# A change to a kernel

A Trainium2 kernel in Tile for eight cores. Each change is traced through the code before it is run; then its result is given, and at the end why.

## The inputs

From the reference program:

~~~python
kernel_name = 'mk_metaformer_d1_conv_nchw256_r2_1e14a9'
~~~

The reference program's inputs, by name, type and shape, before any split over the cores:

~~~text
x: bfloat16 [32, 128, 56, 56]
L0_conv_w: bfloat16 [128, 128, 3, 3]
L0_conv_b: bfloat16 [128]
L0_conv_gamma: bfloat16 [128]
L0_conv_beta: bfloat16 [128]
L0_ffn_attention_mask: bfloat16 [8, 1, 1, 2048]
L0_ffn_wr: bfloat16 [128, 1]
L0_ffn_br: bfloat16 [1]
L0_ffn_w1: bfloat16 [128, 512]
L0_ffn_b1: bfloat16 [512]
L0_ffn_w2: bfloat16 [512, 128]
L0_ffn_b2: bfloat16 [128]
~~~

## The kernel

This version passes the check below.

~~~python
import concourse.bass as bass
from concourse import mybir
from concourse.libnrt import PhysicalAddress, get_dma_mask_from_physical, logical_to_physical_core_id
BF = mybir.dt.bfloat16
F32 = mybir.dt.float32
I32 = mybir.dt.int32
ET = mybir.EngineType
AF = mybir.ActivationFunctionType
ALU = mybir.AluOpType
AX = mybir.AxisListType
NIMG = 4
HW = 56
N = HW * HW
ROWS = 8
CH = ROWS * HW
NCH = N // CH
TP = 112
NS = CH // TP
KK = N // 2 - 1
J = 16
NITER = 5
CHIP = [list(range(8))]
GROUPS = [(0, 2), (2, 4), (4, 6), (6, 7)]
PIECES = [[(0, 1), (1, 2), (2, 4)], [(0, 2), (2, 4)], [(0, 2), (2, 4)], [(0, 2), (2, 4)]]
def input_shard_spec():
    return {"x": (("core_a", "core_b", "hbm"), None, None, None)}
def rsqrt_seed(V, pool, y, x, tag):
    shp = list(x.shape)
    it = pool.tile(shp, I32, name=f"ni_{tag}")
    xh = pool.tile(shp, F32, name=f"nx_{tag}")
    V.tensor_scalar(it[:], x.bitcast(I32), 1, None, ALU.logical_shift_right)
    V.tensor_scalar(y.bitcast(I32), it[:], -1.0, float(0x5F3759DF), ALU.mult, ALU.add)
    V.tensor_scalar(xh[:], x, -0.5, None, ALU.mult)
    return xh
def rsqrt(V, pool, y, x, tag, steps):
    xh = rsqrt_seed(V, pool, y, x, tag)
    t = pool.tile(list(x.shape), F32, name=f"nt_{tag}")
    for _ in range(steps):
        V.tensor_tensor(t[:], y, y, ALU.mult)
        V.tensor_tensor(t[:], t[:], xh[:], ALU.mult)
        V.scalar_tensor_tensor(y, t[:], 1.5, y, ALU.add, ALU.mult)
def rsqrt_col(V, pool, y, x, tag, steps):
    xh = rsqrt_seed(V, pool, y, x, tag)
    t = pool.tile(list(x.shape), F32, name=f"nt_{tag}")
    for _ in range(steps):
        V.tensor_scalar(t[:], y, y, xh[:], ALU.mult, ALU.mult)
        V.scalar_tensor_tensor(y, t[:], 1.5, y, ALU.add, ALU.mult)
def kernel(tc, ins, outs):
    nc = tc.nc
    V, S, P, T = nc.vector, nc.scalar, nc.gpsimd, nc.tensor
    out = outs[0]
    xv = ins["x"].rearrange("b c h w -> b c (h w)")
    ov = out.rearrange("b c h w -> b c (h w)")
    with tc.sbuf_pool(name="keep", bufs=1) as keep:
        X = [keep.tile([128, N], BF, name=f"X{i}") for i in range(NIMG)]
        C = [keep.tile([128, N], BF, name=f"C{i}") for i in range(NIMG)]
        wraw = keep.tile([128, 128, 9], BF, name="wraw")
        nc.sync.dma_start(out=wraw[:], in_=ins["L0_conv_w"].rearrange("o i a b -> o i (a b)"))
        for a, b in [(0, 4), (4, 7)]:
            nc.scalar.dma_start(out=X[0][:, a * CH:b * CH], in_=xv[0][:, a * CH:b * CH])
        for i in range(1, NIMG):
            nc.sync.dma_start(out=X[i][:], in_=xv[i])
        w1 = keep.tile([128, 512], BF, name="w1")
        nc.sync.dma_start(out=w1[:], in_=ins["L0_ffn_w1"][:, :])
        w2 = keep.tile([128, 4, 128], BF, name="w2")
        nc.sync.dma_start(out=w2[:], in_=ins["L0_ffn_w2"].rearrange("(m p) d -> p m d", p=128))
        vecs = keep.tile([128, 8], BF, name="vecs")
        for k, nm in enumerate(["L0_conv_gamma", "L0_conv_beta", "L0_ffn_b2"]):
            nc.sync.dma_start(out=vecs[:, k:k + 1], in_=ins[nm].rearrange("(p o) -> p o", o=1))
        nc.sync.dma_start(out=vecs[:, 3:4], in_=ins["L0_ffn_wr"][:, :])
        nc.sync.dma_start(out=vecs[:, 4:8], in_=ins["L0_ffn_b1"].rearrange("(m p) -> p m", p=128))
        brb = keep.tile([1, 1], BF, name="brb")
        nc.sync.dma_start(out=brb[:], in_=ins["L0_ffn_br"].rearrange("(p o) -> p o", o=1))
        warm = keep.tile([128, 1], F32, name="warm")
        V.memset(warm[:], 0.0)
        S.activation(warm[:], warm[:], AF.Gelu_apprx_tanh)
        ident = keep.tile([128, 128], BF, name="ident")
        V.memset(ident[:], 1.0)
        P.affine_select(out=ident[:], in_=ident[:], pattern=[[-1, 128]], compare_op=ALU.is_equal, fill=0.0, base=0, channel_multiplier=1)
        cmat = keep.tile([128, 128], BF, name="cmat")
        V.tensor_scalar(cmat[:], ident[:], 1.0 / 128, None, ALU.subtract)
        ones = keep.tile([128, 128], BF, name="ones")
        onesf = keep.tile([128, 128], F32, name="onesf")
        mcol = keep.tile([128, 1], BF, name="mcol")
        m1 = keep.tile([128, 4, 32], F32, name="m1")
        jcol = keep.tile([128, 1], F32, name="jcol")
        vf = keep.tile([128, 8], F32, name="vf")
        wrc = keep.tile([128, NCH, 4, 32], BF, name="wrc")
        rb4 = [keep.tile([TP, NS, 4, 32], BF, name=f"rb4{i}") for i in range(2)]
        sta = keep.tile([128, 8, 2], F32, name="sta")
        smine = keep.tile([128, 2], F32, name="smine")
        stepc = keep.tile([128, NITER], F32, name="stepc")
        jstep = keep.tile([128, NITER], F32, name="jstep")
        lo0 = keep.tile([128, 1], F32, name="lo0")
        brc = keep.tile([128, 1], F32, name="brc")
        alpha = keep.tile([128, 1], F32, name="alpha")
        ag = keep.tile([128, 1], F32, name="ag")
        ha2 = keep.tile([128, 1], F32, name="ha2")
        na2 = keep.tile([128, 1], F32, name="na2")
        gm = keep.tile([128, J], F32, name="gm")
        sc = keep.tile([128, 1], F32, name="sc")
        bi = keep.tile([128, 1], F32, name="bi")
        with tc.sbuf_pool(name="p1", bufs=1) as p1, \
                tc.psum_pool(name="ps1", bufs=2) as ps1:
            pads = [p1.tile([128, HW + 2, HW + 2], BF, name=f"pad{i}") for i in range(NIMG)]
            for pad in pads:
                P.memset(pad[:, 0:HW + 2:HW + 1, :], 0.0)
                P.memset(pad[:, 1:HW + 1, 0:HW + 2:HW + 1], 0.0)
            wsum = p1.tile([128, 9], F32, name="wsum")
            V.tensor_reduce(wsum[:], wraw[:].rearrange("o i t -> o t i"), AX.X, ALU.add)
            V.tensor_scalar(wsum[:], wsum[:], 1.0 / 128, None, ALU.mult)
            wc = p1.tile([128, 9, 128], F32, name="wc")
            wsg = p1.tile([128, 9, 128], BF, name="wsg")
            wT = p1.tile([128, 9, 128], BF, name="wT")
            for a in range(0, 9, 3):
                V.tensor_tensor(wc[:, a:a + 3, :], wraw[:].rearrange("o i t -> o t i")[:, a:a + 3, :],
                                wsum[:, a:a + 3].unsqueeze(2).to_broadcast([128, 3, 128]), ALU.subtract)
                S.activation(wsg[:, a:a + 3, :], wc[:, a:a + 3, :], AF.Sign)
                pt = ps1.tile([128, 3, 128], BF, name="pm")
                for t in range(3):
                    T.transpose(pt[:, t, :], wsg[:, a + t, :], ident[:])
                V.tensor_copy(wT[:, a:a + 3, :], pt[:])
            stats = p1.tile([128, NIMG * NCH, 6], F32, name="stats")
            def center(i):
                for a, b in GROUPS:
                    pm = ps1.tile([128, 2, 512], F32, name="pm")
                    for k in range(a, b):
                        T.matmul(pm[:, k - a, 0:CH], cmat[:], X[i][:, k * CH:(k + 1) * CH], start=True, stop=True)
                    S.activation(pads[i][:, 1 + a * ROWS:1 + b * ROWS, 1:1 + HW].rearrange("p (g r) w -> p g r w", r=ROWS),
                                 pm[:, 0:b - a, 0:CH].rearrange("p g (r w) -> p g r w", w=HW), AF.Sign)
            def conv(i):
                pad = pads[i]
                for a, b in GROUPS:
                    pc = ps1.tile([128, 2, 512], F32, name="pc")
                    for t in range(9):
                        dy, dx = divmod(t, 3)
                        for k in range(a, b):
                            T.matmul(pc[:, k - a, 0:CH].rearrange("p (a b) -> p a b", b=HW), wT[:, t, :],
                                     pad[:, k * ROWS + dy:k * ROWS + dy + ROWS, dx:dx + HW], start=t == 0, stop=t == 8)
                    S.activation(C[i][:, a * CH:b * CH].rearrange("p (g n) -> p g n", n=CH), pc[:, 0:b - a, 0:CH], AF.Identity)
                    for k in range(a, b):
                        V.bn_stats(stats[:, i * NCH + k, :], pc[:, k - a, 0:CH])
            center(0)
            for i in range(NIMG):
                if i + 1 < NIMG:
                    center(i + 1)
                conv(i)
                if i == 0:
                    wa = p1.tile([128, 9, 128], F32, name="wa")
                    S.activation(wa[:], wc[:], AF.Abs)
                    V.tensor_scalar(wa[:], wa[:], 1.0, None, ALU.min, ALU.add, accum_out=alpha[:])
                    V.tensor_scalar(alpha[:], alpha[:], 1.0 / 1152, None, ALU.mult)
                    V.memset(ones[:], 1.0)
                    V.memset(onesf[:], 1.0)
                    V.memset(mcol[:], 1.0 / 128)
                    for r in rb4:
                        V.memset(r[:], 0.0)
                    V.memset(m1[:], 0.0)
                    mv4 = m1[:, :, 0:28].rearrange("p q (r c) -> p q r c", c=NCH)
                    V.memset(m1[:, :, 0:28], 1.0)
                    P.affine_select(out=mv4, in_=mv4, pattern=[[-32, 4], [-NCH, 4], [0, NCH]], compare_op=ALU.is_ge, fill=0.0, base=0, channel_multiplier=1)
                    V.tensor_reduce(jcol[:], mv4[:, :, :, 0], AX.XY, ALU.add)
                    P.affine_select(out=mv4, in_=mv4, pattern=[[32, 4], [NCH, 4], [0, NCH]], compare_op=ALU.is_ge, fill=0.0, base=NCH - 1, channel_multiplier=-1)
                    V.tensor_copy(gm[:].rearrange("p (q r) -> p q r", r=4), mv4[:, :, :, 0])
                    V.memset(wrc[:], 0.0)
                    V.tensor_scalar(ha2[:], alpha[:], alpha[:], 0.5, ALU.mult, ALU.mult)
                    V.tensor_scalar(na2[:], ha2[:], -2.0, None, ALU.mult)
                if i == 1:
                    V.tensor_copy(vf[:], vecs[:])
                    V.tensor_tensor(ag[:], alpha[:], vf[:, 0:1], ALU.mult)
                    for c in range(NCH):
                        V.tensor_copy(wrc[:, c, :, c:c + 3 * NCH + 1:NCH], vecs[:, 3:4].unsqueeze(2).to_broadcast([128, 4, 4]))
                    wr2 = p1.tile([128, 1], F32, name="wr2")
                    V.tensor_tensor(wr2[:], vf[:, 3:4], vf[:, 3:4], ALU.mult)
                    pw = ps1.tile([128, 2], F32, name="pm")
                    T.matmul(pw[:, 0:1], onesf[:], wr2[:], start=True, stop=True)
                    brf = p1.tile([1, 1], F32, name="brf")
                    V.tensor_copy(brf[:], brb[:])
                    T.matmul(pw[:, 1:2], onesf[0:1, :], brf[:], start=True, stop=True)
                    wn = p1.tile([128, 1], F32, name="wn")
                    V.tensor_copy(wn[:], pw[:, 0:1])
                    V.tensor_copy(brc[:], pw[:, 1:2])
                    rad = p1.tile([128, 1], F32, name="rad")
                    rsqrt_col(V, p1, rad[:], wn[:], "r", 3)
                    V.tensor_tensor(rad[:], rad[:], wn[:], ALU.mult)
                    V.tensor_scalar(rad[:], rad[:], 11.5, 1e-20, ALU.mult, ALU.add)
                    for k in range(NITER):
                        V.tensor_scalar(stepc[:, k:k + 1], rad[:], 2.0 / (J + 1) ** (k + 1), None, ALU.mult)
                    V.tensor_scalar(jstep[:], stepc[:], jcol[:], None, ALU.mult)
                    V.tensor_tensor(lo0[:], brc[:], rad[:], ALU.subtract)
            mv = p1.tile([128, 2], F32, name="mv")
            V.bn_aggr(mv[:], stats[:].rearrange("p a b -> p (a b)"))
            V.tensor_scalar(smine[:, 0:1], mv[:, 0:1], 0.125, None, ALU.mult)
            e2 = p1.tile([128, 1], F32, name="e2")
            V.scalar_tensor_tensor(e2[:], mv[:, 0:1], mv[:, 0:1], mv[:, 1:2], ALU.mult, ALU.add)
            V.tensor_scalar(smine[:, 1:2], e2[:], 0.125, None, ALU.mult)
        recv = {}
        for i in range(NIMG):
            for p, (a, b) in enumerate(PIECES[i]):
                w = (GROUPS[b - 1][1] - GROUPS[a][0]) * CH
                if i < 1:
                    recv[i, p] = [keep.tile([128, w], BF, name=f"rv{i}_{p}_{k}") for k in range(7)]
                else:
                    recv[i, p] = [nc.dram_tensor(f"rvd{i}_{p}_{k}", [128, w], BF) for k in range(7)]
        order = list(recv)
        flat = [b[:] for r in recv.values() for b in r]
        pid = nc.sync.partition_id()
        with tc.sbuf_pool(name="p2", bufs=2) as p2, \
                tc.psum_pool(name="ps2", bufs=2) as ps2, \
                tc.collective(replica_groups=CHIP, shared_outs=[sta[:]] + flat, sems=1 + len(recv)) as cc:
            cc.remote_dma_broadcast_einops(sta[:], smine[:], remote_sem=cc.sems[0], repeat="R p f -> S p R f")
            cc.wait_inc(cc.sems[0], 16, acquire=[sta[:]])
            tot = p2.tile([128, 2], F32, name="tot", bufs=1)
            V.tensor_reduce(tot[:], sta[:].rearrange("p r f -> p f r"), AX.X, ALU.add)
            nv = p2.tile([128, 1], F32, name="nv", bufs=1)
            V.scalar_tensor_tensor(nv[:], tot[:, 0:1], tot[:, 0:1], tot[:, 1:2], ALU.mult, ALU.subtract)
            ve0 = p2.tile([128, 1], F32, name="ve0", bufs=1)
            V.tensor_scalar(ve0[:], nv[:], na2[:], 1e-5, ALU.mult, ALU.add)
            it0 = p2.tile([128, 1], I32, name="it0", bufs=1)
            V.tensor_scalar(it0[:], ve0[:].bitcast(I32), 1, None, ALU.logical_shift_right)
            rs = p2.tile([128, 1], F32, name="rs", bufs=1)
            V.tensor_scalar(rs[:].bitcast(I32), it0[:], -1.0, float(0x5F3759DF), ALU.mult, ALU.add)
            xh0 = p2.tile([128, 1], F32, name="xh0", bufs=1)
            V.tensor_scalar(xh0[:], nv[:], ha2[:], -0.5e-5, ALU.mult, ALU.add)
            nm = p2.tile([128, 1], F32, name="nm", bufs=1)
            V.tensor_scalar(nm[:], tot[:, 0:1], -1.0, None, ALU.mult)
            t0 = p2.tile([128, 1], F32, name="t0", bufs=1)
            for _ in range(2):
                V.tensor_scalar(t0[:], rs[:], rs[:], xh0[:], ALU.mult, ALU.mult)
                V.scalar_tensor_tensor(rs[:], t0[:], 1.5, rs[:], ALU.add, ALU.mult)
            V.tensor_tensor(sc[:], rs[:], ag[:], ALU.mult)
            V.scalar_tensor_tensor(bi[:], sc[:], nm[:], vf[:, 1:2], ALU.mult, ALU.add)
            st = [dict() for _ in range(NIMG)]
            def Z(i, g):
                d = st[i]
                if "z" not in d:
                    d["z"] = p2.tile([128, N], BF, name="z")
                z, t = d["z"], C[i]
                a, b = GROUPS[g]
                s = slice(a * CH, b * CH)
                S.activation(z[:, s], C[i][:, s], AF.Relu, bias=bi[:], scale=sc[:])
                (V if i < 2 else P).tensor_tensor(t[:, s], z[:, s], X[i][:, s], ALU.add)
            def E(i, g):
                d = st[i]
                if "tcn" not in d:
                    d["tcn"] = p2.tile([128, N], BF, name="tcn")
                    d["pv"] = ps2.tile([TP, NCH, NS], F32, name="small", bufs=1)
                t, tcn, sq, pv = C[i], d["tcn"], d["z"], d["pv"]
                a, b = GROUPS[g]
                s = slice(a * CH, b * CH)
                pm = ps2.tile([128, 2, 512], F32, name="ph")
                for k in range(a, b):
                    T.matmul(pm[:, k - a, 0:CH], cmat[:], t[:, k * CH:(k + 1) * CH], start=True, stop=True)
                S.activation(tcn[:, s].rearrange("p (g n) -> p g n", n=CH), pm[:, 0:b - a, 0:CH], AF.Identity)
                (V if i == 0 else P).tensor_tensor(sq[:, s], tcn[:, s], tcn[:, s], ALU.mult)
                for k in range(a, b):
                    for c in range(NS):
                        o = k * CH + c * TP
                        T.matmul(pv[:, k, c:c + 1], sq[:, o:o + TP], mcol[:], start=True, stop=True)
            def R(i):
                d = st[i]
                ve = p2.tile([TP, NCH, NS], F32, name="ve")
                V.tensor_scalar(ve[:], d["pv"][:], 1e-5, None, ALU.add)
                rf = p2.tile([TP, NCH, NS], F32, name="rf")
                rsqrt(V, p2, rf[:], ve[:], "l", 2)
                rb = rb4[i % 2]
                V.tensor_copy(rb[:, :, :, 0:NCH], rf[:].rearrange("p c s -> p s c").unsqueeze(2).to_broadcast([TP, NS, 4, NCH]))
                prt = ps2.tile([128, NS, TP], BF, name="small", bufs=1)
                for s in range(NS):
                    T.transpose(prt[:, s, :], rb[:, s, :, :].rearrange("p a b -> p (a b)"), ident[0:TP, 0:TP])
                rt = p2.tile([128, CH], BF, name="rt")
                V.tensor_copy(rt[:], prt[:].rearrange("p a b -> p (a b)"))
                d["rt"] = rt
            def G(i):
                d = st[i]
                t, tcn, rt = C[i], d["tcn"], d["rt"]
                bc = p2.tile([128, N], BF, name="bc")
                tn = p2.tile([128, N], BF, name="tn")
                pw7 = ps2.tile([128, CH], F32, name="w7p", bufs=1)
                for c in range(NCH):
                    s = slice(c * CH, (c + 1) * CH)
                    V.stream_shuffle(bc[:, s].bitcast(I32), rt[:].bitcast(I32), [c] * 32)
                    V.tensor_tensor(tn[:, s], tcn[:, s], bc[:, s], ALU.mult)
                    T.matmul(pw7[:], wrc[:, c, :, :].rearrange("p a b -> p (a b)"), tn[:, s], start=c == 0, stop=c == NCH - 1)
                for a, b in GROUPS:
                    s = slice(a * CH, b * CH)
                    P.tensor_tensor(t[:, s], t[:, s], tn[:, s], ALU.add)
                w7 = p2.tile([128, CH], F32, name="w7")
                V.tensor_scalar(w7[:], pw7[:], brc[:], None, ALU.add)
                d["tn"], d["w7"] = tn, w7
            def B(i):
                d = st[i]
                w7 = d["w7"]
                lo = p2.tile([128, 1], F32, name="lo")
                thr = p2.tile([128, 1], F32, name="thr")
                base = p2.tile([128, 1], F32, name="base")
                junk = p2.tile([128, CH], BF, name="junk")
                cnt = p2.tile([128, 1], F32, name="cnt")
                num = p2.tile([128, 1], F32, name="num")
                fl = p2.tile([128, J], F32, name="fl")
                V.tensor_tensor(thr[:], lo0[:], jstep[:, 0:1], ALU.add)
                prev = lo0
                for it in range(NITER):
                    V.tensor_scalar(junk[:], w7[:], thr[:], None, ALU.is_ge, ALU.add, accum_out=cnt[:])
                    pj = ps2.tile([128, J], F32, name="small", bufs=1)
                    T.matmul(pj[:], cnt[:].to_broadcast([128, 128]), gm[:], start=True, stop=True)
                    if it + 1 < NITER:
                        V.tensor_tensor(base[:], prev[:], jstep[:, it + 1:it + 2], ALU.add)
                    V.tensor_scalar(fl[:], pj[:], float(KK), None, ALU.is_ge, ALU.add, accum_out=num[:])
                    if it + 1 < NITER:
                        V.scalar_tensor_tensor(thr[:], num[:], stepc[:, it:it + 1], base[:], ALU.mult, ALU.add)
                    V.scalar_tensor_tensor(lo[:], num[:], stepc[:, it:it + 1], prev[:], ALU.mult, ALU.add)
                    prev = lo
                g7 = p2.tile([128, CH], BF, name="g7")
                V.scalar_tensor_tensor(g7[:], w7[:], lo[:], w7[:], ALU.is_ge, ALU.mult)
                d["g7"] = g7
                d["gb"] = p2.tile([128, N], BF, name="gb")
            def F(i, g):
                d = st[i]
                tn, gb, t, o = d["tn"], d["gb"], C[i], X[i]
                a, b = GROUPS[g]
                h = p2.tile([128, 4, 2, CH], BF, name="h")
                for m in range(4):
                    ph = ps2.tile([128, 2, 512], F32, name="ph")
                    for k in range(a, b):
                        T.matmul(ph[:, k - a, 0:CH], w1[:, m * 128:(m + 1) * 128], tn[:, k * CH:(k + 1) * CH], start=True, stop=True)
                    S.activation(h[:, m, 0:b - a, :], ph[:, 0:b - a, 0:CH], AF.Gelu_apprx_tanh, bias=vf[:, 4 + m:5 + m])
                for k in range(a, b):
                    s = slice(k * CH, (k + 1) * CH)
                    py = ps2.tile([128, CH], F32, name="py")
                    for m in range(4):
                        T.matmul(py[:], w2[:, m, :], h[:, m, k - a, :], start=m == 0, stop=m == 3)
                    V.stream_shuffle(gb[:, s].bitcast(I32), d["g7"][:].bitcast(I32), [k] * 32)
                    yg = p2.tile([128, CH], BF, name="yg")
                    V.scalar_tensor_tensor(yg[:], py[:], vf[:, 2:3], gb[:, s], ALU.add, ALU.mult)
                    V.tensor_tensor(o[:, s], yg[:], t[:, s], ALU.add)
            def send(i, p):
                bufs = recv[i, p]
                sem = cc.sems[1 + order.index((i, p))]
                a, b = PIECES[i][p]
                src = X[i][:, GROUPS[a][0] * CH:GROUPS[b - 1][1] * CH]
                for arm in tc.SwitchCoreId([ET.Pool], n=512):
                    rank = arm.logical % 8
                    if rank == 0:
                        n = 0
                        for k in range(1, 8):
                            sp = logical_to_physical_core_id(arm.logical + k, arm.node_id_4)
                            n += bin(get_dma_mask_from_physical(sp, arm.pa.phys)).count("1")
                        cc.wait_inc(sem, n, acquire=[x[:] for x in bufs])
                        continue
                    d = logical_to_physical_core_id(arm.logical - rank, arm.node_id_4)
                    pa = PhysicalAddress.from_phys(d)
                    mask = get_dma_mask_from_physical(arm.pa.phys, d)
                    cc.remote_dma(bufs[rank - 1][:], src, remote_sem=sem, pid=pa.pnc, routing_id=pa.rid, dma_engine_mask=mask)
            def FF(i, groups):
                for g in groups:
                    F(i, g)
                    for p, (a, b) in enumerate(PIECES[i]):
                        if b == g + 1:
                            send(i, p)
            with tc.manual_schedule(engines={ET.Pool, ET.Activation}):
                Z(0, 0); Z(0, 1); E(0, 0); Z(0, 2); E(0, 1); Z(0, 3); E(0, 2); E(0, 3)
                R(0)
                for g in range(4):
                    Z(1, g)
                for g in range(4):
                    E(1, g)
                R(1)
                G(0); B(0)
                FF(0, [0, 1])
                for g in range(4):
                    Z(2, g)
                G(1); B(1)
                FF(0, [2, 3])
                for g in range(4):
                    E(2, g)
                R(2)
                FF(1, [0, 1])
                for g in range(4):
                    Z(3, g)
                G(2); B(2)
                FF(1, [2, 3])
                for g in range(4):
                    E(3, g)
                R(3)
                FF(2, [0, 1])
                G(3); B(3)
                FF(2, [2, 3])
                FF(3, [0, 1, 2, 3])
            for a in tc.Switch({ET.SP: pid}, n=8):
                if a == 0:
                    for i, p in order:
                        a, b = PIECES[i][p]
                        s = slice(GROUPS[a][0] * CH, GROUPS[b - 1][1] * CH)
                        nc.sync.dma_start(out=ov[i][:, s], in_=X[i][:, s])
                        for k in range(7):
                            nc.sync.dma_start(out=ov[4 * (k + 1) + i][:, s], in_=recv[i, p][k][:])
~~~

## The check

Each version is built for the chip and then run in the instruction-level simulator with its race detector on. The run must end, and the outputs must be finite and agree with the reference within bounds. A version can fail by a data race, a semaphore race, a deadlock, NaN or inf, wrong values, a read of memory that it has not written, or a refusal by the build. The simulator fills memory that was never written with NaN and refuses most reads of bytes that still belong to an earlier tile. Tile gives a tile its slot at its first write; tiles of one tag take their slots in the order in which the code first writes them, while other ready work may be reordered; a deadlock over slots is found when the kernel is built. The race detector takes semaphore waits and drains, with what follows from them, as order. Queue order serves between TensorE's matmuls and transposes, except in the row-tile case below; on another engine it does not order a compute instruction's write after an earlier compute instruction's read, whatever the distance. It also counts as data races, when nothing orders them, two engines on one PSUM bank and 32-partition quadrant, reads included; two matmuls from different row tiles of one tiling mode into one bank and quadrant; and two Pool instructions in which different Q7 cores both read or both write the same 16 partitions, the cores being counted from each operand's start partition. A wait on an engine's compute instruction covers its earlier compute instructions. Most reads of SBUF or PSUM bytes last written under another tensor's name are refused, padding included.

## Change 1, to the kernel above

~~~diff
--- before.py
+++ after.py
@@ -45,6 +45,66 @@
     for _ in range(steps):
         V.tensor_scalar(t[:], y, y, xh[:], ALU.mult, ALU.mult)
         V.scalar_tensor_tensor(y, t[:], 1.5, y, ALU.add, ALU.mult)
+class Plan:
+    LAT = {"A": 0.2, "V": 0.15, "P": 0.2, "T": 0.3}
+    def __init__(self, caps):
+        self.ops, self.caps, self.users = [], caps, {}
+    def op(self, eng, dur, due, fn, deps=(), bufs=()):
+        k = len(self.ops)
+        self.ops.append((eng, dur, due, fn, [d for d in deps if d is not None], bufs))
+        for b in bufs:
+            self.users[b] = self.users.get(b, 0) + 1
+        return k
+    def run(self):
+        ops, n = self.ops, len(self.ops)
+        end, free, order = {}, dict.fromkeys("AVPT", 0.0), []
+        left, allocs, gone, last = dict(self.users), {}, {}, {}
+        todo = sorted(range(n), key=lambda k: (ops[k][2], k))
+        t = 0.0
+        while todo:
+            nxt, started = 1e9, False
+            for k in todo:
+                eng, dur, due, fn, deps, bufs = ops[k]
+                if free[eng] > t:
+                    nxt = min(nxt, free[eng])
+                    continue
+                if any(d not in end for d in deps):
+                    continue
+                ready = max([end[d] + self.LAT[ops[d][0]] for d in deps], default=0.0)
+                new = [b for b in bufs if b not in last]
+                ok = True
+                for b in new:
+                    al = allocs.get(b[0], [])
+                    if len(al) >= self.caps[b[0]]:
+                        old = al[len(al) - self.caps[b[0]]]
+                        if old not in gone:
+                            ok = False
+                            break
+                        ready = max(ready, gone[old] + 0.2)
+                if not ok:
+                    continue
+                if ready > t:
+                    nxt = min(nxt, ready)
+                    continue
+                for b in new:
+                    allocs.setdefault(b[0], []).append(b)
+                    last[b] = 0.0
+                end[k] = free[eng] = t + dur
+                for b in bufs:
+                    left[b] -= 1
+                    last[b] = max(last[b], end[k])
+                    if not left[b]:
+                        gone[b] = last[b]
+                order.append(k)
+                todo.remove(k)
+                started = True
+                break
+            if not started:
+                assert nxt < 1e9, "the plan is stuck"
+                t = nxt
+        for k in order:
+            ops[k][3]()
+        return end
 def kernel(tc, ins, outs):
     nc = tc.nc
     V, S, P, T = nc.vector, nc.scalar, nc.gpsimd, nc.tensor
@@ -98,6 +158,8 @@
         ha2 = keep.tile([128, 1], F32, name="ha2")
         na2 = keep.tile([128, 1], F32, name="na2")
         gm = keep.tile([128, J], F32, name="gm")
+        brow = keep.tile([1, 128], BF, name="brow")
+        orow = keep.tile([1, CH], BF, name="orow")
         sc = keep.tile([128, 1], F32, name="sc")
         bi = keep.tile([128, 1], F32, name="bi")
         with tc.sbuf_pool(name="p1", bufs=1) as p1, \
@@ -177,6 +239,8 @@
                     brf = p1.tile([1, 1], F32, name="brf")
                     V.tensor_copy(brf[:], brb[:])
                     T.matmul(pw[:, 1:2], onesf[0:1, :], brf[:], start=True, stop=True)
+                    V.tensor_copy(brow[:], brb[:].to_broadcast([1, 128]))
+                    V.memset(orow[:], 1.0)
                     wn = p1.tile([128, 1], F32, name="wn")
                     V.tensor_copy(wn[:], pw[:, 0:1])
                     V.tensor_copy(brc[:], pw[:, 1:2])
@@ -230,110 +294,6 @@
                 V.scalar_tensor_tensor(rs[:], t0[:], 1.5, rs[:], ALU.add, ALU.mult)
             V.tensor_tensor(sc[:], rs[:], ag[:], ALU.mult)
             V.scalar_tensor_tensor(bi[:], sc[:], nm[:], vf[:, 1:2], ALU.mult, ALU.add)
-            st = [dict() for _ in range(NIMG)]
-            def Z(i, g):
-                d = st[i]
-                if "z" not in d:
-                    d["z"] = p2.tile([128, N], BF, name="z")
-                z, t = d["z"], C[i]
-                a, b = GROUPS[g]
-                s = slice(a * CH, b * CH)
-                S.activation(z[:, s], C[i][:, s], AF.Relu, bias=bi[:], scale=sc[:])
-                (V if i < 2 else P).tensor_tensor(t[:, s], z[:, s], X[i][:, s], ALU.add)
-            def E(i, g):
-                d = st[i]
-                if "tcn" not in d:
-                    d["tcn"] = p2.tile([128, N], BF, name="tcn")
-                    d["pv"] = ps2.tile([TP, NCH, NS], F32, name="small", bufs=1)
-                t, tcn, sq, pv = C[i], d["tcn"], d["z"], d["pv"]
-                a, b = GROUPS[g]
-                s = slice(a * CH, b * CH)
-                pm = ps2.tile([128, 2, 512], F32, name="ph")
-                for k in range(a, b):
-                    T.matmul(pm[:, k - a, 0:CH], cmat[:], t[:, k * CH:(k + 1) * CH], start=True, stop=True)
-                S.activation(tcn[:, s].rearrange("p (g n) -> p g n", n=CH), pm[:, 0:b - a, 0:CH], AF.Identity)
-                (V if i == 0 else P).tensor_tensor(sq[:, s], tcn[:, s], tcn[:, s], ALU.mult)
-                for k in range(a, b):
-                    for c in range(NS):
-                        o = k * CH + c * TP
-                        T.matmul(pv[:, k, c:c + 1], sq[:, o:o + TP], mcol[:], start=True, stop=True)
-            def R(i):
-                d = st[i]
-                ve = p2.tile([TP, NCH, NS], F32, name="ve")
-                V.tensor_scalar(ve[:], d["pv"][:], 1e-5, None, ALU.add)
-                rf = p2.tile([TP, NCH, NS], F32, name="rf")
-                rsqrt(V, p2, rf[:], ve[:], "l", 2)
-                rb = rb4[i % 2]
-                V.tensor_copy(rb[:, :, :, 0:NCH], rf[:].rearrange("p c s -> p s c").unsqueeze(2).to_broadcast([TP, NS, 4, NCH]))
-                prt = ps2.tile([128, NS, TP], BF, name="small", bufs=1)
-                for s in range(NS):
-                    T.transpose(prt[:, s, :], rb[:, s, :, :].rearrange("p a b -> p (a b)"), ident[0:TP, 0:TP])
-                rt = p2.tile([128, CH], BF, name="rt")
-                V.tensor_copy(rt[:], prt[:].rearrange("p a b -> p (a b)"))
-                d["rt"] = rt
-            def G(i):
-                d = st[i]
-                t, tcn, rt = C[i], d["tcn"], d["rt"]
-                bc = p2.tile([128, N], BF, name="bc")
-                tn = p2.tile([128, N], BF, name="tn")
-                pw7 = ps2.tile([128, CH], F32, name="w7p", bufs=1)
-                for c in range(NCH):
-                    s = slice(c * CH, (c + 1) * CH)
-                    V.stream_shuffle(bc[:, s].bitcast(I32), rt[:].bitcast(I32), [c] * 32)
-                    V.tensor_tensor(tn[:, s], tcn[:, s], bc[:, s], ALU.mult)
-                    T.matmul(pw7[:], wrc[:, c, :, :].rearrange("p a b -> p (a b)"), tn[:, s], start=c == 0, stop=c == NCH - 1)
-                for a, b in GROUPS:
-                    s = slice(a * CH, b * CH)
-                    P.tensor_tensor(t[:, s], t[:, s], tn[:, s], ALU.add)
-                w7 = p2.tile([128, CH], F32, name="w7")
-                V.tensor_scalar(w7[:], pw7[:], brc[:], None, ALU.add)
-                d["tn"], d["w7"] = tn, w7
-            def B(i):
-                d = st[i]
-                w7 = d["w7"]
-                lo = p2.tile([128, 1], F32, name="lo")
-                thr = p2.tile([128, 1], F32, name="thr")
-                base = p2.tile([128, 1], F32, name="base")
-                junk = p2.tile([128, CH], BF, name="junk")
-                cnt = p2.tile([128, 1], F32, name="cnt")
-                num = p2.tile([128, 1], F32, name="num")
-                fl = p2.tile([128, J], F32, name="fl")
-                V.tensor_tensor(thr[:], lo0[:], jstep[:, 0:1], ALU.add)
-                prev = lo0
-                for it in range(NITER):
-                    V.tensor_scalar(junk[:], w7[:], thr[:], None, ALU.is_ge, ALU.add, accum_out=cnt[:])
-                    pj = ps2.tile([128, J], F32, name="small", bufs=1)
-                    T.matmul(pj[:], cnt[:].to_broadcast([128, 128]), gm[:], start=True, stop=True)
-                    if it + 1 < NITER:
-                        V.tensor_tensor(base[:], prev[:], jstep[:, it + 1:it + 2], ALU.add)
-                    V.tensor_scalar(fl[:], pj[:], float(KK), None, ALU.is_ge, ALU.add, accum_out=num[:])
-                    if it + 1 < NITER:
-                        V.scalar_tensor_tensor(thr[:], num[:], stepc[:, it:it + 1], base[:], ALU.mult, ALU.add)
-                    V.scalar_tensor_tensor(lo[:], num[:], stepc[:, it:it + 1], prev[:], ALU.mult, ALU.add)
-                    prev = lo
-                g7 = p2.tile([128, CH], BF, name="g7")
-                V.scalar_tensor_tensor(g7[:], w7[:], lo[:], w7[:], ALU.is_ge, ALU.mult)
-                d["g7"] = g7
-                d["gb"] = p2.tile([128, N], BF, name="gb")
-            def F(i, g):
-                d = st[i]
-                tn, gb, t, o = d["tn"], d["gb"], C[i], X[i]
-                a, b = GROUPS[g]
-                h = p2.tile([128, 4, 2, CH], BF, name="h")
-                for m in range(4):
-                    ph = ps2.tile([128, 2, 512], F32, name="ph")
-                    for k in range(a, b):
-                        T.matmul(ph[:, k - a, 0:CH], w1[:, m * 128:(m + 1) * 128], tn[:, k * CH:(k + 1) * CH], start=True, stop=True)
-                    S.activation(h[:, m, 0:b - a, :], ph[:, 0:b - a, 0:CH], AF.Gelu_apprx_tanh, bias=vf[:, 4 + m:5 + m])
-                for k in range(a, b):
-                    s = slice(k * CH, (k + 1) * CH)
-                    py = ps2.tile([128, CH], F32, name="py")
-                    for m in range(4):
-                        T.matmul(py[:], w2[:, m, :], h[:, m, k - a, :], start=m == 0, stop=m == 3)
-                    V.stream_shuffle(gb[:, s].bitcast(I32), d["g7"][:].bitcast(I32), [k] * 32)
-                    yg = p2.tile([128, CH], BF, name="yg")
-                    V.scalar_tensor_tensor(yg[:], py[:], vf[:, 2:3], gb[:, s], ALU.add, ALU.mult)
-                    V.tensor_tensor(o[:, s], yg[:], t[:, s], ALU.add)
             def send(i, p):
                 bufs = recv[i, p]
                 sem = cc.sems[1 + order.index((i, p))]
@@ -352,41 +312,157 @@
                     pa = PhysicalAddress.from_phys(d)
                     mask = get_dma_mask_from_physical(arm.pa.phys, d)
                     cc.remote_dma(bufs[rank - 1][:], src, remote_sem=sem, pid=pa.pnc, routing_id=pa.rid, dma_engine_mask=mask)
-            def FF(i, groups):
-                for g in groups:
-                    F(i, g)
-                    for p, (a, b) in enumerate(PIECES[i]):
-                        if b == g + 1:
-                            send(i, p)
-            with tc.manual_schedule(engines={ET.Pool, ET.Activation}):
-                Z(0, 0); Z(0, 1); E(0, 0); Z(0, 2); E(0, 1); Z(0, 3); E(0, 2); E(0, 3)
-                R(0)
+            plan = Plan({"ph": 2, "py": 2, "w7p": 1, "small": 1, "z": 2, "tcn": 2, "tn": 2, "h": 3, "bc": 2, "gb": 2, "yg": 2})
+            op = plan.op
+            tiles = {}
+            def tile(pool, shape, dtype, tag, key, bufs):
+                if (tag, key) not in tiles:
+                    tiles[tag, key] = pool.tile(shape, dtype, name=tag, bufs=bufs)
+                return tiles[tag, key]
+            def sb(tag, key, shape, dtype=BF, bufs=2):
+                return tile(p2, shape, dtype, tag, key, bufs)
+            def ps(tag, key, shape, dtype=F32, bufs=2):
+                return tile(ps2, shape, dtype, tag, key, bufs)
+            def grp(g):
+                a, b = GROUPS[g]
+                return a, b, b - a, slice(a * CH, b * CH)
+            last_evac = None
+            for i in range(NIMG):
+                t, X_ = C[i], X[i]
+                D = 19.0 * i - (5.0 if i else 0.0)
+                zt = lambda i=i: sb("z", i, [128, N])
+                tc_ = lambda i=i: sb("tcn", i, [128, N])
+                tn_ = lambda i=i: sb("tn", i, [128, N])
+                pv_ = lambda i=i: ps("small", (i, 0), [TP, NCH, NS], bufs=1)
+                prt_ = lambda i=i: ps("small", (i, 1), [128, NS, TP], BF, bufs=1)
+                rt_ = lambda i=i: sb("rt", i, [128, CH])
+                w7_ = lambda i=i: ps("w7p", i, [128, 512], bufs=1)
+                adds = ("V", V, 0.55, 0.32) if i == 0 else ("P", P, 1.83, 0.98)
+                zs, ts, es, qs = [], [], [], []
                 for g in range(4):
-                    Z(1, g)
+                    a, b, w, s = grp(g)
+                    zs.append(op("A", 0.95 if w > 1 else 0.57, D + g, lambda s=s, i=i, zt=zt: S.activation(zt()[:, s], C[i][:, s], AF.Relu, bias=bi[:], scale=sc[:]),
+                                 deps=[last_evac], bufs=[("z", i)]))
+                    ts.append(op(adds[0], adds[2 if w > 1 else 3], D + 1 + g, lambda s=s, i=i, zt=zt, e=adds[1]: e.tensor_tensor(C[i][:, s], zt()[:, s], X[i][:, s], ALU.add),
+                                 deps=[zs[-1]], bufs=[("z", i)]))
                 for g in range(4):
-                    E(1, g)
-                R(1)
-                G(0); B(0)
-                FF(0, [0, 1])
+                    a, b, w, s = grp(g)
+                    def mm(i=i, g=g, a=a, b=b):
+                        pm = ps("ph", (i, "e", g), [128, 2, 512])
+                        for k in range(a, b):
+                            T.matmul(pm[:, k - a, 0:CH], cmat[:], C[i][:, k * CH:(k + 1) * CH], start=True, stop=True)
+                    def ev(i=i, g=g, w=w, s=s, tc_=tc_):
+                        S.activation(tc_()[:, s].rearrange("p (g n) -> p g n", n=CH), ps("ph", (i, "e", g), None)[:, 0:w, 0:CH], AF.Identity)
+                    e1 = op("T", 0.23 * w, D + 2 + g, mm, deps=[ts[g]], bufs=[("ph", (i, "e", g))])
+                    e2 = op("A", 0.8 if w > 1 else 0.42, D + 2 + g, ev, deps=[e1], bufs=[("ph", (i, "e", g)), ("tcn", i)])
+                    e3 = op(adds[0], adds[2 if w > 1 else 3], D + 3 + g, lambda s=s, zt=zt, tc_=tc_, e=adds[1]: e.tensor_tensor(zt()[:, s], tc_()[:, s], tc_()[:, s], ALU.mult),
+                            deps=[e2], bufs=[("z", i), ("tcn", i)])
+                    es.append(e2)
+                    def qq(a=a, b=b, pv_=pv_, zt=zt):
+                        for k in range(a, b):
+                            for c in range(NS):
+                                o = k * CH + c * TP
+                                T.matmul(pv_()[:, k, c:c + 1], zt()[:, o:o + TP], mcol[:], start=True, stop=True)
+                    qs.append(op("T", 0.11 * w, D + 4 + g, qq, deps=[e3], bufs=[("z", i), ("small", (i, 0))]))
+                last_evac = es[-1]
+                ve, y, it_, xh, tt = [sb(f"r{k}", i, [TP, NCH, NS], I32 if k == 2 else F32) for k in range(5)]
+                rb = rb4[i % 2]
+                chain = [lambda ve=ve, pv_=pv_: V.tensor_scalar(ve[:], pv_()[:], 1e-5, None, ALU.add),
+                         lambda ve=ve, it_=it_: V.tensor_scalar(it_[:], ve[:].bitcast(I32), 1, None, ALU.logical_shift_right),
+                         lambda ve=ve, xh=xh: V.tensor_scalar(xh[:], ve[:], -0.5, None, ALU.mult),
+                         lambda y=y, it_=it_: V.tensor_scalar(y[:].bitcast(I32), it_[:], -1.0, float(0x5F3759DF), ALU.mult, ALU.add)]
+                for _ in range(2):
+                    chain += [lambda y=y, tt=tt: V.tensor_tensor(tt[:], y[:], y[:], ALU.mult),
+                              lambda xh=xh, tt=tt: V.tensor_tensor(tt[:], tt[:], xh[:], ALU.mult),
+                              lambda y=y, tt=tt: V.scalar_tensor_tensor(y[:], tt[:], 1.5, y[:], ALU.add, ALU.mult)]
+                chain += [lambda y=y, rb=rb: V.tensor_copy(rb[:, :, :, 0:NCH], y[:].rearrange("p c s -> p s c").unsqueeze(2).to_broadcast([TP, NS, 4, NCH]))]
+                prev = None
+                for k, fn in enumerate(chain):
+                    prev = op("V", 0.1, D + 8, fn, deps=[prev] if prev is not None else qs, bufs=[("small", (i, 0))] if k == 0 else [])
+                def tr(rb=rb, prt_=prt_):
+                    for s in range(NS):
+                        T.transpose(prt_()[:, s, :], rb[:, s, :, :].rearrange("p a b -> p (a b)"), ident[0:TP, 0:TP])
+                r1 = op("T", 0.25, D + 8, tr, deps=[prev], bufs=[("small", (i, 1))])
+                r2 = op("V", 0.3, D + 9, lambda rt_=rt_, prt_=prt_: V.tensor_copy(rt_()[:], prt_()[:].rearrange("p a b -> p (a b)")), deps=[r1], bufs=[("small", (i, 1))])
+                gs, ws, us = [], [], []
                 for g in range(4):
-                    Z(2, g)
-                G(1); B(1)
-                FF(0, [2, 3])
+                    a, b, w, s = grp(g)
+                    bk = [("bc", (i, g))]
+                    bc_ = lambda i=i, g=g: sb("bc", (i, g), [128, 2, CH])
+                    sh = [op("V", 0.3, D + 9 + g, lambda c=c, a=a, bc_=bc_, rt_=rt_: V.stream_shuffle(bc_()[:, c - a, :].bitcast(I32), rt_()[:].bitcast(I32), [c] * 32),
+                             deps=[r2], bufs=bk) for c in range(a, b)]
+                    gs.append(op("V", 0.55 if w > 1 else 0.3, D + 9.5 + g, lambda s=s, w=w, bc_=bc_, tn_=tn_, tc_=tc_: V.tensor_tensor(tn_()[:, s], tc_()[:, s], bc_()[:, 0:w, :].rearrange("p a b -> p (a b)"), ALU.mult),
+                                 deps=sh, bufs=bk + [("tcn", i), ("tn", i)]))
+                    def ww(g=g, a=a, b=b, w7_=w7_, tn_=tn_):
+                        if g == 0:
+                            T.matmul(w7_()[:, 0:CH], brow[:], orow[:], start=True, stop=False)
+                        for c in range(a, b):
+                            T.matmul(w7_()[:, 0:CH], wrc[:, c, :, :].rearrange("p a b -> p (a b)"), tn_()[:, c * CH:(c + 1) * CH], start=False, stop=c == NCH - 1)
+                    ws.append(op("T", 0.23 * (w + (g == 0)), D + 10 + g, ww, deps=[gs[-1]], bufs=[("w7p", i), ("tn", i)]))
+                    ue = ("V", V, 0.55, 0.32) if i == 0 else ("P", P, 1.83, 0.98)
+                    us.append(op(ue[0], ue[2 if w > 1 else 3], D + 18 + 3 * g, lambda s=s, i=i, tn_=tn_, e=ue[1]: e.tensor_tensor(C[i][:, s], C[i][:, s], tn_()[:, s], ALU.add),
+                                 deps=[gs[-1], e1], bufs=[("tn", i)]))
+                stp = [sb(f"stp{k}", i, [128, J + 1]) if False else sb(f"stp{k}", i, [128, J + 1], F32) for k in range(NITER + 1)]
+                c0 = [op("V", 0.1, D + 8, lambda k=k, stp=stp: V.tensor_copy(stp[k][:, 0:J], stepc[:, k:k + 1].to_broadcast([128, J]))) for k in range(NITER)]
+                c0.append(op("V", 0.1, D + 8, lambda stp=stp: V.tensor_copy(stp[0][:, J:J + 1], lo0[:])))
+                c0.append(op("V", 0.1, D + 13, lambda w7_=w7_: V.memset(w7_()[:, CH + J:CH + J + 1], 1e9), deps=ws, bufs=[("w7p", i)]))
+                w7s_ = lambda i=i: sb("w7s", i, [128, CH], F32)
+                prev = c0
+                for it in range(NITER):
+                    junk_ = sb("junk", 0, [128, CH], bufs=1)
+                    cnt = sb(f"cnt{it}", i, [128, 1], F32)
+                    fl = sb("fl", 0, [128, J + 1], F32, bufs=1)
+                    b1 = op("V", 0.6, D + 13 + 1.5 * it, lambda it=it, stp=stp, junk_=junk_, cnt=cnt, w7_=w7_: V.scalar_tensor_tensor(
+                        junk_[:], w7_()[:, 0:CH], stp[it][:, J:J + 1], jstep[:, it:it + 1].to_broadcast([128, CH]), ALU.subtract, ALU.is_ge, accum_out=cnt[:]),
+                        deps=prev + ws, bufs=[("w7p", i)])
+                    b2 = op("T", 0.1, D + 13 + 1.5 * it - 2, lambda cnt=cnt, w7_=w7_: T.matmul(w7_()[:, CH:CH + J], cnt[:].to_broadcast([128, 128]), gm[:], start=True, stop=True),
+                            deps=[b1], bufs=[("w7p", i)])
+                    b3 = op("V", 0.1, D + 13 + 1.5 * it, lambda it=it, stp=stp, fl=fl, w7_=w7_: V.scalar_tensor_tensor(
+                        fl[:], w7_()[:, CH:CH + J + 1], float(KK), stp[it][:], ALU.is_ge, ALU.mult, accum_out=stp[it + 1][:, J:J + 1]), deps=[b2], bufs=[("w7p", i)])
+                    prev = [b3]
+                    if it == 0:
+                        bw = op("V", 0.55, D + 20, lambda w7_=w7_, w7s_=w7s_: V.tensor_copy(w7s_()[:], w7_()[:, 0:CH]), deps=[b1], bufs=[("w7p", i)])
+                g7_ = lambda i=i: sb("g7", i, [128, CH])
+                bg = op("V", 0.6, D + 20, lambda stp=stp, g7_=g7_, w7s_=w7s_: V.scalar_tensor_tensor(g7_()[:], w7s_()[:], stp[NITER][:, J:J + 1], w7s_()[:], ALU.is_ge, ALU.mult),
+                        deps=prev + [bw])
+                fs = []
                 for g in range(4):
-                    E(2, g)
-                R(2)
-                FF(1, [0, 1])
-                for g in range(4):
-                    Z(3, g)
-                G(2); B(2)
-                FF(1, [2, 3])
-                for g in range(4):
-                    E(3, g)
-                R(3)
-                FF(2, [0, 1])
-                G(3); B(3)
-                FF(2, [2, 3])
-                FF(3, [0, 1, 2, 3])
+                    a, b, w, s = grp(g)
+                    hk = ("h", (i, g))
+                    h_ = lambda i=i, g=g: sb("h", (i, g), [128, 4, 2, CH], bufs=3)
+                    acts = []
+                    for m in range(4):
+                        pk = ("ph", (i, g, m))
+                        def f1(i=i, g=g, m=m, a=a, b=b, tn_=tn_):
+                            ph = ps("ph", (i, g, m), [128, 2, 512])
+                            for k in range(a, b):
+                                T.matmul(ph[:, k - a, 0:CH], w1[:, m * 128:(m + 1) * 128], tn_()[:, k * CH:(k + 1) * CH], start=True, stop=True)
+                        def ge(i=i, g=g, m=m, w=w, h_=h_):
+                            S.activation(h_()[:, m, 0:w, :], ps("ph", (i, g, m), None)[:, 0:w, 0:CH], AF.Gelu_apprx_tanh, bias=vf[:, 4 + m:5 + m])
+                        due = 19.0 * i + 13 + 4 * g + m
+                        p = op("T", 0.23 * w, due, f1, deps=[gs[g]], bufs=[pk, ("tn", i)])
+                        acts.append(op("A", 0.9 if w > 1 else 0.52, due, ge, deps=[p], bufs=[pk, hk]))
+                    gk, yk = ("gb", (i, g)), ("yg", (i, g))
+                    gb_ = lambda i=i, g=g: sb("gb", (i, g), [128, 2, CH])
+                    yg_ = lambda i=i, g=g: sb("yg", (i, g), [128, 2, CH])
+                    ys = []
+                    for k in range(a, b):
+                        due = 19.0 * i + 17 + 4 * g
+                        def f2(i=i, k=k, a=a, h_=h_):
+                            py = ps("py", (i, k), [128, CH])
+                            for m in range(4):
+                                T.matmul(py[:], w2[:, m, :], h_()[:, m, k - a, :], start=m == 0, stop=m == 3)
+                        p = op("T", 0.92, due, f2, deps=acts, bufs=[("py", (i, k)), hk])
+                        q = op("V", 0.3, due, lambda k=k, a=a, gb_=gb_, g7_=g7_: V.stream_shuffle(gb_()[:, k - a, :].bitcast(I32), g7_()[:].bitcast(I32), [k] * 32), deps=[bg], bufs=[gk])
+                        ys.append(op("V", 0.6, due, lambda i=i, k=k, a=a, gb_=gb_, yg_=yg_: V.scalar_tensor_tensor(
+                            yg_()[:, k - a, :], ps("py", (i, k), None)[:], vf[:, 2:3], gb_()[:, k - a, :], ALU.add, ALU.mult), deps=[p, q], bufs=[("py", (i, k)), gk, yk]))
+                    fs.append(op("V", 0.55 if w > 1 else 0.32, due, lambda i=i, s=s, w=w, yg_=yg_: V.tensor_tensor(
+                        X[i][:, s], yg_()[:, 0:w, :].rearrange("p a b -> p (a b)"), C[i][:, s], ALU.add), deps=ys + [us[g]], bufs=[yk]))
+                    for p, (x, z) in enumerate(PIECES[i]):
+                        if z == g + 1:
+                            op("P", 0.5, 0, lambda i=i, p=p: send(i, p), deps=fs[x:z])
+            with tc.manual_schedule(engines={ET.Pool, ET.Activation, ET.PE, ET.DVE}):
+                plan.run()
             for a in tc.Switch({ET.SP: pid}, n=8):
                 if a == 0:
                     for i, p in order:
~~~

### Trace

1. Hunks in order.
   - Hunk 1 adds class `Plan`, a build-time list scheduler. It models engines A, V, P, T, an issue `due`, `deps`, and `bufs` with capacities per tag, then calls the recorded closures in its chosen order.
   - Hunk 2 adds `brow` [1,128] and `orow` [1,448], both BF, in `keep`.
   - Hunk 3 writes both on V inside `if i == 1`.
   - Hunk 4 removes Z, E, R, G, B and F. Their tags were `z`, `tcn`, `small`, `ph`, `w7p`, `py` and others.
   - Hunk 5 removes FF and the hand order. It builds the ops with tags `z`, `tcn`, `tn`, `bc`, `gb`, `yg`, `h`, `r0..r4`, `rt`, `stp0..stp5`, `w7s`, `cnt0..4`, `junk`, `fl`, `g7` and the PSUM tags. It then replays them under `manual_schedule(engines={ET.Pool, ET.Activation, ET.PE, ET.DVE})`.

2. New bias operands. `V.tensor_copy(brow[:], brb[:].to_broadcast([1, 128]))` and `V.memset(orow[:], 1.0)` write all that `T.matmul(w7_()[:, 0:CH], brow[:], orow[:], start=True, stop=False)` reads. That product is K=1, both operands start at partition 0, and the output is [128,448] fp32, 1792 bytes within one bank. The later `wrc` matmuls use `start=False` and add `br` to each column, which replaces the old `brc` add. The values are equivalent.

3. PSUM room. `ph` is [128,2,512] fp32, two banks, times 2 slots: 4 banks. `py` has 2, `w7p` 1, `small` 1. The sum is 8 of 8. In SBUF, `w7` (1792 bytes), the whole-image `bc` and the whole-image `gb` shrink or go, while `h` gains one slot of 7168 bytes. The smaller `bc` and `gb` save 2 × 2 × (6272 − 1792) = 17920 bytes, so space falls.

4. Does the `w7p` bank survive its second use? Columns 0:448 hold w7. The `gm` product goes to 448:464 with `start=True`, and column 464 is set by `V.memset(..., 1e9)`. By the Trainium skill's PSUM page, a first matmul clears the written-bits of the bank but leaves the data. The w7 columns get no further accumulation after `ws`, because the b1 ops depend on `prev + ws`. Column 464 is never a matmul output. Thus `fl` reads 17 columns: 16 counts and one 1e9, which is ≥ 1567. The last column passes `stp[it][:, J]` through, so the accumulator gives lo + num·step. The arithmetic holds. For b1, b2 and b3, PE and DVE alternate on the bank through true dependencies b1→b2→b3.

5. Closures. `zt`, `tc_`, `tn_`, `w7_`, `rt_`, `gb_`, `yg_`, `h_`, `stp`, `cnt` and `fl` are bound as defaults, and `i`, `g`, `a`, `k` likewise where used. `ps("ph", (i, "e", g), None)` finds an existing key, because the evacuation depends on its matmul and is replayed later. Each `py` read also depends on its writer. These close.

6. Operand legality of the new V forms. `scalar_tensor_tensor(junk_, w7_()[:,0:CH], stp[it][:, J:J+1], jstep...to_broadcast, ...)` has one PSUM tensor, one SBUF tensor and a [P,1] pointer scalar. `fl` has PSUM and SBUF. At most one tensor input is in PSUM, as the Trainium skill's PSUM page demands. All operands start at partition 0.

7. Slots against the plan. `Plan` is told capacities only for ph, py, w7p, small, z, tcn, tn, h, bc, gb and yg. Tags `r*`, `rt`, `stp*`, `cnt*`, `w7s` and `g7` have `bufs=2` with one tile per image, and four images use them. Nothing in `Plan.run` delays image 2's first write until image 0's last read on those tags. Does some dependency do it instead?
   - `r*`: image 2's chain follows its `qs`, which follows `ev` on `("tcn", 2)`. That capacity frees only after image 0's `gs`, which come after image 0's chain. Closed.
   - `rt`: the same gate, since `gs` follow every `sh` that reads `rt`. Closed.
   - `stp*`: the writers are `c0 = [op("V", 0.1, D + 8, lambda k=k, stp=stp: V.tensor_copy(stp[k][:, 0:J], ...)) for k in range(NITER)]` and the `lo0` copy. Neither has `deps` or `bufs`. Nothing gates them but an idle V.

8. The loop by hand, engine V. `run` takes, in due order, any op whose `ready <= t`; the due value never holds an op back.
   - At t=0, `free["V"]` is 0. Image 0's first V op with a smaller due is `ts[0]`, which needs `zs[0]`. That op runs on A from 0 to 0.95, so `ts[0]` is ready at 1.15. V therefore starts the `c0` copies.
   - Image 0's six copies (due 8) occupy 0 to 0.6. Image 1's six (D=14, due 22) occupy 0.6 to about 1.2. That is two tiles each of `stp0`, so both slots of the tag are taken.
   - At about 1.2 `ts[0]` runs until about 1.75. `zs[1]` ends at 1.9, so `ts[1]` is ready at 2.1. V is idle at 1.75, and the lowest-due ready V op is image 2's `c0` with k=0 (D=33, due 41), `ready = 0.0`. It starts.
   - So `V.tensor_copy(stp[0][:, 0:J], ...)` of image 2 enters the order before any image 0 `qs`, and long before image 0's b1 and b3. Rounding of the 0.1 sums does not matter: V has nothing else ready in several such gaps.

9. What does that write need? Image 2's `stp0` is the third tile of a tag with two slots, and it takes a slot at this first write. The oldest `stp0` belongs to image 0. Its readers are still to come on V: b1 reads `stp[0][:, J:J + 1]` and b3 of it=0 reads `stp[0][:]`. Image 1's `stp0` is also unread. Neither slot can be released.

10. Can the readers overtake? The replay is under `manual_schedule` with `ET.DVE` listed, so DVE instructions keep the order in which the code writes them. Image 2's copy heads the DVE queue, and b1 and b3 of image 0 stand behind it on the same engine. The copy waits for the release, and the release waits for instructions behind the copy. That is a closed cycle on every run, because the plan is deterministic.

11. Remaining places, briefly. `g7` and `w7s` have no capacity either, but their writers need `w7p` and `tn` of image 2, which come after much of image 0. `junk` and `fl` are one tile each, rewritten on V by the same names, so Tile orders them. `send` follows `fs` and its arms are unchanged.

12. Weighing. Arithmetic, banks and closures hold as traced. The one certain fault is the `stp` tag: two slots, four images, and dependency-free copies that the greedy planner hoists to the start of a fixed DVE order. Tile looks for slot cycles while building, so the forecast is a deadlock found at the build, before any simulation.

Verdict before the run: it deadlocks (chance of passing: 5 in 100).

### Result

The version deadlocked.

~~~text
concourse.bass_interp.DeadlockException: Deadlock detected!
Tile stp0_737 (needed by I-782, InstTensorCopy from kernel.py::406) is waiting for a slot of tag 'stp0' (without tag= or offset=, a tile's tag is its name) of pool 'p2' (bufs=2); all of that tag's slots are held by stp0_703, stp0_721.
If the tiles on a line above must be live at the same time, raise bufs= for their tag or give some of them another tag.
Core 0, ins I-783, InstTensorCopy from kernel.py::406 deadlocked waiting for instruction I-782, InstTensorCopy from kernel.py::406 to start in instruction I-783
Core 0, ins I-788, InstTensorCopy from kernel.py::406 deadlocked waiting for instruction I-783, InstTensorCopy from kernel.py::406 to start in instruction I-788
Core 0, ins I-790, InstTensorTensor from kernel.py::346 deadlocked waiting for instruction I-789, InstTensorCopy from kernel.py::406 to start in instruction I-790
Core 0, ins I-791, InstTensorCopy from kernel.py::406 deadlocked waiting for instruction I-790, InstTensorTensor from kernel.py::346 to start in instruction I-791
Core 0, ins I-792, InstTensorCopy from kernel.py::407 deadlocked waiting for instruction I-791, InstTensorCopy from kernel.py::406 to start in instruction I-792
Core 0, ins I-796, InstMatmult from kernel.py::353 deadlocked waiting for instruction I-790, InstTensorTensor from kernel.py::346 to complete in instruction I-796
Core 0, ins I-797, InstMatmult from kernel.py::353 deadlocked waiting for instruction I-790, InstTensorTensor from kernel.py::346 to complete in instruction I-797
Core 0, ins I-797, InstMatmult from kernel.py::353 deadlocked waiting for instruction I-796, InstMatmult from kernel.py::353 to start in instruction I-797
Core 0, ins I-798, InstTensorCopy from kernel.py::406 deadlocked waiting for instruction I-792, Ins
~~~

## Trying a fix

Steps 7 to 10 found this: stp0_737, needed by I-782, is the third stp0 tile, and stp0_703 and stp0_721 hold both slots. One slot per image cures every early copy without changing the plan. g7 also lacks planner capacity, so it gets the same.

~~~diff
--- before.py
+++ after.py
@@ -403,5 +403,5 @@
                     us.append(op(ue[0], ue[2 if w > 1 else 3], D + 18 + 3 * g, lambda s=s, i=i, tn_=tn_, e=ue[1]: e.tensor_tensor(C[i][:, s], C[i][:, s], tn_()[:, s], ALU.add),
                                  deps=[gs[-1], e1], bufs=[("tn", i)]))
-                stp = [sb(f"stp{k}", i, [128, J + 1]) if False else sb(f"stp{k}", i, [128, J + 1], F32) for k in range(NITER + 1)]
+                stp = [sb(f"stp{k}", i, [128, J + 1], F32, NIMG) for k in range(NITER + 1)]
                 c0 = [op("V", 0.1, D + 8, lambda k=k, stp=stp: V.tensor_copy(stp[k][:, 0:J], stepc[:, k:k + 1].to_broadcast([128, J]))) for k in range(NITER)]
                 c0.append(op("V", 0.1, D + 8, lambda stp=stp: V.tensor_copy(stp[0][:, J:J + 1], lo0[:])))
@@ -423,5 +423,5 @@
                     if it == 0:
                         bw = op("V", 0.55, D + 20, lambda w7_=w7_, w7s_=w7s_: V.tensor_copy(w7s_()[:], w7_()[:, 0:CH]), deps=[b1], bufs=[("w7p", i)])
-                g7_ = lambda i=i: sb("g7", i, [128, CH])
+                g7_ = lambda i=i: sb("g7", i, [128, CH], bufs=NIMG)
                 bg = op("V", 0.6, D + 20, lambda stp=stp, g7_=g7_, w7s_=w7s_: V.scalar_tensor_tensor(g7_()[:], w7s_()[:], stp[NITER][:, J:J + 1], w7s_()[:], ALU.is_ge, ALU.mult),
                         deps=prev + [bw])
~~~

Four images write four tiles per stp tag, so no early copy waits for a slot. The planner never reads these counts, so its order stays. Twelve more small slots and two of 896 bytes add about 3.3 KB, which the smaller bc and gb had already freed. The r, rt, cnt and w7s tags stay gated by tcn, w7p or due order. The deadlock hid the simulation, so the shared w7p bank and the fused counts remain untested. Chance of passing: 69 in 100.

The patched version passed the check.

The run confirms that four slots for the `stp` tags, with the plan's order unchanged, clear the deadlock in the check; the patched version was not run on a chip. The patch cures the fault and gives up a little SBUF space only. The `g7` edit had no run of its own, so its need is not proven. The try's 3.3 KB is too high: twelve slots of 68 bytes and two of 896 are 2608 bytes per partition, or 2944 with each small slot rounded up to 96. `w7s` is the like place: two slots, uncounted by the planner, and held apart by the single `w7p` slot together with due order.

## Why change 1 failed

Tile gives a tile its slot at its first write, by the stated build behaviour. In an engine order fixed by hand, a first write that finds no free slot holds up all that stands behind it on its engine. It must therefore not wait for a reader of an older tile that is itself behind it, directly or through a chain over other engines. Image 2's first write of `stp0` stood ahead of image 0's `b1` and `b3` on the same engine. Before the change, `thr`, `lo` and `base` of an image were written and read inside one `B(i)`, in image order, steps came straight from the shared `stepc`, and `ET.DVE` was not in the manual schedule.

On a chip. The build stops while the instructions are being ordered, so no program exists and nothing reaches a chip.

The trace in hindsight. The forecast was right; steps 8 to 10 decided it.

Step 3 misleads in part: it lists "`w7` (1792 bytes)" among what shrinks or goes. `w7s` is [128, CH] F32, again 1792 bytes with two slots, so nothing is saved there; its 17920 bytes for `bc` and `gb` recount correctly. It also leaves out `yg`, which grows from 896 to 1792 bytes per slot.

Step 7 is too broad on `stp*`: the `c0` copies write only `stp0` to `stp4`. Column J of `stp1` to `stp5` is written by `b3` through `accum_out`, and `b3` depends on `b2`, so `stp5` has no ungated writer. The step lists `cnt*` as uncounted and does not say what closes it: `w7p` has capacity 1, so image 2's b1 comes after image 0's last b2, which reads `cnt4`.

Step 11 closes `g7` and `w7s` loosely, with "after much of image 0"; no line is shown to close them. For `w7s`, image 0's `bg` is ready by the time `w7p` passes to image 2, and its due is lower than image 2's `bw`. For `g7`, no dependency holds image 2's `bg` behind image 0's last shuffle. The patched version gives `g7` four slots, so the runs do not settle whether two would have served.

To carry over. When a hand-written planner fixes an engine's order in Tile, check every pool tag with fewer slots than tiles: either the planner must count it, or its dependencies and order must keep each later first write from waiting for a reader that cannot run before it. A reader on the same engine must come first in that engine's order. Ops without dependencies are the first to be hoisted.
